# A change to a kernel

A Trainium2 kernel in Tile for eight cores. Each change is traced through the code before it is run; then its result is given, and at the end why.

## The inputs

From the reference program:

~~~python
kernel_name = 'mk_adaln_ffn_d1_seqx_r4_35b4e8'
~~~

The reference program's inputs, by name, type and shape, before any split over the cores:

~~~text
x: bfloat16 [128, 64, 1024]
cond_128: bfloat16 [128, 128]
L0_cond_W0: bfloat16 [128, 128]
L0_cond_b0: bfloat16 [128]
L0_cond_W1: bfloat16 [128, 128]
L0_cond_b1: bfloat16 [128]
L0_cond_W2: bfloat16 [128, 8]
L0_cond_b2: bfloat16 [8]
L0_cond_weight: bfloat16 [8, 64, 64, 1]
L0_cond_bias_k: bfloat16 [8, 64]
L0_ffn_W_base: bfloat16 [1024, 1024]
L0_ffn_b_base: bfloat16 [1024]
L0_ffn_W_router: bfloat16 [8, 1024]
L0_ffn_A: bfloat16 [8, 16, 1024]
L0_ffn_B: bfloat16 [8, 1024, 16]
~~~

## The kernel

This version passes the check below.

~~~python
from concourse import mybir
from concourse.libnrt import CoreAddress, logical_to_physical_core_id
from concourse.replica_groups import get_dma_mask_from_physical
BF = mybir.dt.bfloat16
F32 = mybir.dt.float32
U32 = mybir.dt.uint32
ACT = mybir.ActivationFunctionType
ALU = mybir.AluOpType
E = mybir.EngineType
AX = mybir.AxisListType
NT = 8
def input_shard_spec():
    eight = ("core_a", "core_b", "hbm")
    return {
        "x": (eight, None, None),
        "cond_128": (eight, None),
        "L0_ffn_W_base": (None, eight),
        "L0_ffn_W_router": (None, eight),
        "L0_ffn_A": (None, None, eight),
        "L0_ffn_B": (eight, None, None),
    }
def kernel(tc, ins, outs):
    nc = tc.nc
    x, out = ins["x"], outs[0]
    V, S, P, T = nc.vector, nc.scalar, nc.gpsimd, nc.tensor
    with tc.sbuf_pool(name="const", bufs=1) as cp, tc.sbuf_pool(name="work", bufs=2) as wp, \
            tc.psum_pool(name="psum", bufs=1) as pp:
        def ct(shape, dt, name):
            return cp.tile(shape, dt, name=name)
        def ps(shape, dt, tag, bufs):
            return pp.tile(shape, dt, tag=tag, bufs=bufs, name=tag)
        cond = ct([16, 128], BF, "cond")
        W0 = ct([128, 128], BF, "W0")
        W1 = ct([128, 128], BF, "W1")
        W2 = ct([128, 8], BF, "W2")
        b0 = ct([128, 1], BF, "b0")
        b1 = ct([128, 1], BF, "b1")
        b2 = ct([1, 8], BF, "b2")
        wk = ct([128, 4, 64], BF, "wk")
        bk = ct([8, 64], BF, "bk")
        bb = ct([128, 1024], BF, "bb")
        An = ct([128, 128], BF, "An")
        Rn = ct([8, 128], BF, "Rn")
        Bn = ct([128, 8, 16], BF, "Bn")
        Wn = ct([128, 2, 512], BF, "Wn")
        xt = [ct([128, 1024], BF, f"xt{i}") for i in range(NT)]
        sd = nc.sync.dma_start
        ad = nc.scalar.dma_start
        gd = nc.gpsimd.dma_start
        Wd = ins["L0_ffn_W_base"][:].rearrange("(c p j) k -> c p (j k)", c=2, p=128)
        def xload(t):
            sd(out=xt[t][:], in_=x[2 * t:2 * t + 2].rearrange("b i d -> (b i) d"))
        ident = ct([128, 128], BF, "ident")
        P.memset(ident[:], 1.0)
        P.affine_select(out=ident[:], in_=ident[:], pattern=[[-1, 128]], compare_op=ALU.is_equal,
                        fill=0.0, base=0, channel_multiplier=1)
        sd(out=cond[:], in_=ins["cond_128"][:, :])
        ad(out=W0[:], in_=ins["L0_cond_W0"][:, :])
        sd(out=Wn[:, 0], in_=Wd[0])
        ad(out=b0[:], in_=ins["L0_cond_b0"][:].unsqueeze(1))
        gd(out=An[:], in_=ins["L0_ffn_A"][:].rearrange("e r d -> (e r) d"))
        gd(out=Rn[:], in_=ins["L0_ffn_W_router"][:, :])
        sd(out=b1[:], in_=ins["L0_cond_b1"][:].unsqueeze(1))
        ad(out=W1[:], in_=ins["L0_cond_W1"][:, :])
        sd(out=W2[:], in_=ins["L0_cond_W2"][:, :])
        sd(out=Wn[:, 1], in_=Wd[1])
        gd(out=b2[:], in_=ins["L0_cond_b2"][:].unsqueeze(0))
        gd(out=wk[:], in_=ins["L0_cond_weight"][:].rearrange("k (g s) i c -> g k s (i c)", g=16))
        gd(out=bk[:], in_=ins["L0_cond_bias_k"][:, :])
        xload(0)
        sd(out=Bn[:], in_=ins["L0_ffn_B"][:].rearrange("e (p j) r -> (e p) j r", p=128))
        sd(out=bb[:], in_=ins["L0_ffn_b_base"][:].unsqueeze(0).to_broadcast([128, 1024]))
        for t in range(1, NT):
            xload(t)
        gmask = ct([128, 16], BF, "gmask")
        P.memset(gmask[:], 1.0)
        P.affine_select(out=gmask[:], in_=gmask[:], pattern=[[-8, 16]], compare_op=ALU.is_ge,
                        fill=0.0, base=0, channel_multiplier=1)
        P.affine_select(out=gmask[:], in_=gmask[:], pattern=[[8, 16]], compare_op=ALU.is_ge,
                        fill=0.0, base=7, channel_multiplier=-1)
        iota = ct([128, 8], F32, "iota")
        P.iota(iota[:], pattern=[[1, 8]], base=0, channel_multiplier=0,
               allow_small_or_imprecise_dtypes=True)
        ones = ct([8, 128], BF, "ones")
        V.memset(ones[:], 1.0)
        warm = ct([1, 1], F32, "warm")
        S.activation(warm[:], ones[0:1, 0:1], ACT.Gelu)
        wm = [ct([128, 648], BF, "wm0"), ct([128, 512], BF, "wm1")]
        WA = [ct([128, 8, 648], BF, "WA0"), ct([128, 8, 512], BF, "WA1")]
        bm = ct([16, 1024], BF, "bm")
        BT = ct([128, 1024], BF, "BT")
        recv = [ct([128, 7, 1024], BF, f"recv{t}") for t in range(NT)]
        bd = ct([128, NT, 64], BF, "bd")
        agb = ct([128, 16, 64], F32, "agb")
        zT, hw, hT, xb, op = {}, {}, {}, {}, {}
        osb = xt
        shared = [r[:] for r in recv] + [WA[0][:], WA[1][:], BT[:]]
        with tc.collective(replica_groups=[list(range(8))], shared_outs=shared, sems=19) as cc:
            cT = ps([128, 16], BF, "h", 1)
            T.transpose(cT[:], cond[:], ident[:16, :16])
            condT = ct([128, 16], BF, "condT")
            V.tensor_copy(condT[:], cT[:])
            h1p = ps([128, 16], F32, "h", 1)
            T.matmul(h1p[:], W0[:], condT[:], start=True, stop=True)
            h1 = ct([128, 16], BF, "h1")
            S.activation(h1[:], h1p[:], ACT.Gelu, bias=b0[:])
            def wtrans(c):
                tp = ps([128, 4, 128], BF, "o", 4)
                for j in range(4):
                    T.transpose(tp[:, j], Wn[:, c, j * 128:(j + 1) * 128], ident[:])
                V.tensor_copy(wm[c][:, :512].rearrange("k (p j) -> k p j", j=4),
                              tp[:].rearrange("k j p -> k p j"))
            wtrans(0)
            h2p = ps([128, 16], F32, "h", 1)
            T.matmul(h2p[:], W1[:], h1[:], start=True, stop=True)
            h2 = ct([128, 16], BF, "h2")
            S.activation(h2[:], h2p[:], ACT.Gelu, bias=b1[:])
            tp = ps([128, 136], BF, "o", 4)
            T.transpose(tp[:, :128], An[:], ident[:])
            T.transpose(tp[:, 128:], Rn[:], ident[:8, :8])
            V.tensor_copy(wm[0][:, 512:], tp[:])
            cc.remote_dma_broadcast_einops(WA[0][:], wm[0][:], remote_sem=cc.sems[0], repeat="R p f -> S p R f")
            lp = ps([16, 8], F32, "h", 1)
            T.matmul(lp[:], ones[0:1, :16], b2[:], start=True, stop=False)
            T.matmul(lp[:], h2[:], W2[:], start=False, stop=True)
            nm = ct([16, 1], F32, "nm")
            V.tensor_reduce(nm[:], lp[:], AX.X, ALU.max)
            dl = ct([16, 8], F32, "dl")
            V.tensor_scalar(dl[:], lp[:], nm[:], None, ALU.subtract)
            th = ct([16, 8], F32, "th")
            S.activation(th[:], dl[:], ACT.Tanh, scale=0.5)
            den = ct([16, 8], F32, "den")
            V.tensor_scalar(den[:], th[:], -1.0, 1.0, ALU.mult, ALU.add)
            V.reciprocal(den[:], den[:])
            ex = ct([16, 8], F32, "ex")
            sm = ct([16, 1], F32, "sm")
            V.scalar_tensor_tensor(ex[:], th[:], 1.0, den[:], ALU.add, ALU.mult, accum_out=sm[:])
            V.reciprocal(sm[:], sm[:])
            attr = ct([16, 16, 8], BF, "attr")
            V.tensor_scalar(attr[:], ex[:].unsqueeze(1).to_broadcast([16, 16, 8]), sm[:], None, ALU.mult)
            aT = ps([128, 16], F32, "h", 1)
            T.matmul(aT[:], attr[:].rearrange("b g k -> b (g k)"), ident[:16, :16], start=True, stop=True)
            attbd = ct([128, 16, 16], BF, "attbd")
            abk = ct([8, 16, 64], BF, "abk")
            def blend(lo, hi):
                n = hi - lo
                V.tensor_tensor(attbd[:, :, 2 * lo:2 * hi],
                                aT[:, 2 * lo:2 * hi].unsqueeze(1).to_broadcast([128, 16, 2 * n]),
                                gmask[:].unsqueeze(2).to_broadcast([128, 16, 2 * n]), ALU.mult)
                bp = ps([128, 4, 16, n], F32, "ht", 1)
                for s in range(4):
                    for h in range(2):
                        T.matmul(bp[h * 64:h * 64 + 64, s], wk[:, s],
                                 attbd[:].rearrange("p g (j h) -> p h g j", h=2)[:, h, :, lo:hi],
                                 start=True, stop=True)
                V.tensor_copy(bd[:, lo:hi].rearrange("p j (g s) -> p s g j", s=4), bp[:])
            def aggbias(lo, hi):
                n = hi - lo
                V.tensor_tensor(abk[:, 2 * lo:2 * hi], aT[:8, 2 * lo:2 * hi].unsqueeze(2).to_broadcast([8, 2 * n, 64]),
                                bk[:].unsqueeze(1).to_broadcast([8, 2 * n, 64]), ALU.mult)
                for a in range(2 * lo, 2 * hi, 8):
                    b = min(a + 8, 2 * hi)
                    gp = ps([128, b - a, 64], F32, "z", 2)
                    T.matmul(gp[:], ones[:], abk[:, a:b], start=True, stop=True)
                    S.copy(agb[:, a:b], gp[:])
            def conv(t):
                zT[t] = wp.tile([128, 8, 2, 64], BF, tag="zT", bufs=3, name="zT")
                zp = [ps([128, 8, 64], F32, "z", 2) for _ in range(2)]
                for k in range(8):
                    for b in range(2):
                        r = slice(b * 64, b * 64 + 64)
                        T.matmul(zp[b][:, k], xt[t][r, k * 128:(k + 1) * 128], bd[r, t], start=True, stop=True)
                for b in range(2):
                    V.tensor_tensor(zT[t][:, :, b], zp[b][:],
                                    agb[:, 2 * t + b].unsqueeze(1).to_broadcast([128, 8, 64]), ALU.add)
            def zk(t, k):
                return zT[t][:, k].rearrange("p b o -> p (b o)")
            def hpart(t):
                hp = ps([128, 136], F32, "h", 1)
                for k in range(8):
                    T.matmul(hp[:], zk(t, k), WA[0][:, k, 512:], start=(k == 0), stop=(k == 7))
                lg = hp[:, 128:136]
                mx = wp.tile([128, 8], F32, tag="mx", name="mx")
                V.max(mx[:], lg)
                ix = wp.tile([128, 8], U32, tag="ix", name="ix")
                V.max_index(ix[:], mx[:], lg)
                dd = wp.tile([128, 1], F32, tag="dd", name="dd")
                V.tensor_tensor(dd[:], mx[:, 0:1], mx[:, 1:2], ALU.subtract)
                tt = wp.tile([128, 1], F32, tag="tt", name="tt")
                S.activation(tt[:], dd[:], ACT.Tanh, scale=0.5)
                ixf = wp.tile([128, 2], F32, tag="ixf", name="ixf")
                V.tensor_copy(ixf[:], ix[:, :2])
                o2 = wp.tile([128, 8], F32, tag="o2", name="o2")
                V.tensor_scalar(o2[:], iota[:], ixf[:, 1:2], None, ALU.is_equal)
                su = wp.tile([128, 8], F32, tag="su", name="su")
                V.scalar_tensor_tensor(su[:], iota[:], ixf[:, 0:1], o2[:], ALU.is_equal, ALU.add)
                di = wp.tile([128, 8], F32, tag="di", name="di")
                V.scalar_tensor_tensor(di[:], iota[:], ixf[:, 0:1], o2[:], ALU.is_equal, ALU.subtract)
                c = wp.tile([128, 8], F32, tag="c", name="c")
                V.scalar_tensor_tensor(c[:], di[:], tt[:], su[:], ALU.mult, ALU.add)
                hw[t] = wp.tile([128, 8, 16], BF, tag="hw", name="hw")
                V.tensor_tensor(hw[t][:], hp[:, :128].rearrange("p (e r) -> p e r", r=16),
                                c[:].unsqueeze(2).to_broadcast([128, 8, 16]), ALU.mult)
            def hwT(t):
                htp = ps([128, 128], BF, "ht", 1)
                T.transpose(htp[:], hw[t][:].rearrange("p e r -> p (e r)"), ident[:])
                hT[t] = wp.tile([128, 128], BF, tag="hT", name="hT")
                S.copy(hT[t][:], htp[:])
            def xbias(t):
                xb[t] = wp.tile([128, 1024], F32, tag="xb", bufs=2, name="xb")
                P.tensor_tensor(xb[t][:], xt[t][:], bb[:], ALU.add)
            def main(t, c):
                op[t, c] = ps([128, 512], F32, "o", 4)
                for k in range(8):
                    T.matmul(op[t, c][:], zk(t, k), WA[c][:, k, :512], start=(k == 0), stop=False)
            def fin(t, c):
                s = slice(c * 512, (c + 1) * 512)
                T.matmul(op[t, c][:], hT[t][:], BT[:, s], start=False, stop=True)
                V.tensor_tensor(osb[t][:, s], op[t, c][:], xb[t][:, s], ALU.add)
            of = out[:].rearrange("(r c b) i d -> r c (b i) d", r=8, c=NT)
            wave = 3
            def send(t, c):
                nonlocal wave
                s = slice(c * 512, c * 512 + 512)
                for arm in tc.SwitchCoreId([E.Pool, E.SP], n=128):
                    rank = arm.logical % 8
                    root = arm.logical - rank
                    root_ph = logical_to_physical_core_id(root, 0)
                    if rank == 0:
                        tot = sum(bin(get_dma_mask_from_physical(
                            logical_to_physical_core_id(root + q, 0), root_ph)).count("1") for q in range(1, 8))
                        cc.wait_inc(cc.sems[wave], tot, acquire=[recv[t][:, :, s]])
                        sd(out=of[0, t][:, s], in_=osb[t][:, s])
                        sd(out=of[1:8, t][:, :, s].rearrange("r p d -> p r d"), in_=recv[t][:, :, s])
                    else:
                        dst = CoreAddress.from_physical(root_ph)
                        cc.remote_dma(recv[t][:, rank - 1, s], osb[t][:, s], remote_sem=cc.sems[wave],
                                      pid=dst.pnc, routing_id=dst.rid,
                                      dma_engine_mask=get_dma_mask_from_physical(arm.pa.phys, root_ph))
                wave += 1
            blend(0, 2)
            aggbias(0, 2)
            wtrans(1)
            cc.remote_dma_broadcast_einops(WA[1][:], wm[1][:], remote_sem=cc.sems[1], repeat="R p f -> S p R f")
            xbias(0)
            conv(0)
            tp = ps([16, 8, 128], BF, "o", 4)
            for j in range(8):
                T.transpose(tp[:, j], Bn[:, j], ident[:])
            S.copy(bm[:].rearrange("q (p j) -> q p j", j=8), tp[:].rearrange("q j p -> q p j"))
            cc.remote_dma_broadcast_einops(BT[:], bm[:], remote_sem=cc.sems[2], repeat="R q f -> S (R q) f")
            cc.wait_inc(cc.sems[0], 16, acquire=[WA[0][:]])
            hpart(0)
            main(0, 0)
            blend(2, NT)
            aggbias(2, NT)
            conv(1)
            hwT(0)
            cc.wait_inc(cc.sems[2], 16, acquire=[BT[:]])
            fin(0, 0)
            send(0, 0)
            hpart(1)
            xbias(1)
            cc.wait_inc(cc.sems[1], 16, acquire=[WA[1][:]])
            main(0, 1)
            fin(0, 1)
            send(0, 1)
            for t in range(1, NT):
                if t + 1 < NT:
                    conv(t + 1)
                    xbias(t + 1)
                hwT(t)
                main(t, 0)
                fin(t, 0)
                send(t, 0)
                if t + 1 < NT:
                    hpart(t + 1)
                main(t, 1)
                fin(t, 1)
                send(t, 1)
~~~

## The check

Each version is built for the chip and then run in the instruction-level simulator with its race detector on. The run must end, and the outputs must be finite and agree with the reference within bounds. A version can fail by a data race, a semaphore race, a deadlock, NaN or inf, wrong values, a read of memory that it has not written, or a refusal by the build. The simulator fills memory that was never written with NaN and refuses most reads of bytes that still belong to an earlier tile. Tile gives a tile its slot at its first write; tiles of one tag take their slots in the order in which the code first writes them, while other ready work may be reordered; a deadlock over slots is found when the kernel is built. The race detector takes semaphore waits and drains, with what follows from them, as order. Queue order serves between TensorE's matmuls and transposes, except in the row-tile case below; on another engine it does not order a compute instruction's write after an earlier compute instruction's read, whatever the distance. It also counts as data races, when nothing orders them, two engines on one PSUM bank and 32-partition quadrant, reads included; two matmuls from different row tiles of one tiling mode into one bank and quadrant; and two Pool instructions in which different Q7 cores both read or both write the same 16 partitions, the cores being counted from each operand's start partition. A wait on an engine's compute instruction covers its earlier compute instructions. Most reads of SBUF or PSUM bytes last written under another tensor's name are refused, padding included.

## Change 1, to the kernel above

~~~diff
--- before.py
+++ after.py
@@ -1,3 +1,4 @@
+from contextlib import ExitStack
 from concourse import mybir
 from concourse.libnrt import CoreAddress, logical_to_physical_core_id
 from concourse.replica_groups import get_dma_mask_from_physical
@@ -24,7 +25,7 @@
     x, out = ins["x"], outs[0]
     V, S, P, T = nc.vector, nc.scalar, nc.gpsimd, nc.tensor
     with tc.sbuf_pool(name="const", bufs=1) as cp, tc.sbuf_pool(name="work", bufs=2) as wp, \
-            tc.psum_pool(name="psum", bufs=1) as pp:
+            tc.psum_pool(name="psum", bufs=1) as pp, ExitStack() as order:
         def ct(shape, dt, name):
             return cp.tile(shape, dt, name=name)
         def ps(shape, dt, tag, bufs):
@@ -39,6 +40,7 @@
         wk = ct([128, 4, 64], BF, "wk")
         bk = ct([8, 64], BF, "bk")
         bb = ct([128, 1024], BF, "bb")
+        brow = ct([1, 1024], BF, "brow")
         An = ct([128, 128], BF, "An")
         Rn = ct([8, 128], BF, "Rn")
         Bn = ct([128, 8, 16], BF, "Bn")
@@ -49,42 +51,11 @@
         gd = nc.gpsimd.dma_start
         Wd = ins["L0_ffn_W_base"][:].rearrange("(c p j) k -> c p (j k)", c=2, p=128)
         def xload(t):
-            sd(out=xt[t][:], in_=x[2 * t:2 * t + 2].rearrange("b i d -> (b i) d"))
-        ident = ct([128, 128], BF, "ident")
-        P.memset(ident[:], 1.0)
-        P.affine_select(out=ident[:], in_=ident[:], pattern=[[-1, 128]], compare_op=ALU.is_equal,
-                        fill=0.0, base=0, channel_multiplier=1)
-        sd(out=cond[:], in_=ins["cond_128"][:, :])
-        ad(out=W0[:], in_=ins["L0_cond_W0"][:, :])
-        sd(out=Wn[:, 0], in_=Wd[0])
-        ad(out=b0[:], in_=ins["L0_cond_b0"][:].unsqueeze(1))
-        gd(out=An[:], in_=ins["L0_ffn_A"][:].rearrange("e r d -> (e r) d"))
-        gd(out=Rn[:], in_=ins["L0_ffn_W_router"][:, :])
-        sd(out=b1[:], in_=ins["L0_cond_b1"][:].unsqueeze(1))
-        ad(out=W1[:], in_=ins["L0_cond_W1"][:, :])
-        sd(out=W2[:], in_=ins["L0_cond_W2"][:, :])
-        sd(out=Wn[:, 1], in_=Wd[1])
-        gd(out=b2[:], in_=ins["L0_cond_b2"][:].unsqueeze(0))
-        gd(out=wk[:], in_=ins["L0_cond_weight"][:].rearrange("k (g s) i c -> g k s (i c)", g=16))
-        gd(out=bk[:], in_=ins["L0_cond_bias_k"][:, :])
-        xload(0)
-        sd(out=Bn[:], in_=ins["L0_ffn_B"][:].rearrange("e (p j) r -> (e p) j r", p=128))
-        sd(out=bb[:], in_=ins["L0_ffn_b_base"][:].unsqueeze(0).to_broadcast([128, 1024]))
-        for t in range(1, NT):
-            xload(t)
-        gmask = ct([128, 16], BF, "gmask")
-        P.memset(gmask[:], 1.0)
-        P.affine_select(out=gmask[:], in_=gmask[:], pattern=[[-8, 16]], compare_op=ALU.is_ge,
-                        fill=0.0, base=0, channel_multiplier=1)
-        P.affine_select(out=gmask[:], in_=gmask[:], pattern=[[8, 16]], compare_op=ALU.is_ge,
-                        fill=0.0, base=7, channel_multiplier=-1)
-        iota = ct([128, 8], F32, "iota")
-        P.iota(iota[:], pattern=[[1, 8]], base=0, channel_multiplier=0,
-               allow_small_or_imprecise_dtypes=True)
-        ones = ct([8, 128], BF, "ones")
-        V.memset(ones[:], 1.0)
-        warm = ct([1, 1], F32, "warm")
-        S.activation(warm[:], ones[0:1, 0:1], ACT.Gelu)
+            return sd(out=xt[t][:], in_=x[2 * t:2 * t + 2].rearrange("b i d -> (b i) d"))
+        def after(inst, earlier):
+            tc.add_manual_dep(inst.ins, earlier.ins.name,
+                              mybir.DependencyInfo(mybir.DependencyClass.Sync, mybir.DependencyReason.DATA),
+                              reason="keeps the load behind the exchange")
         wm = [ct([128, 648], BF, "wm0"), ct([128, 512], BF, "wm1")]
         WA = [ct([128, 8, 648], BF, "WA0"), ct([128, 8, 512], BF, "WA1")]
         bm = ct([16, 1024], BF, "bm")
@@ -96,6 +67,40 @@
         osb = xt
         shared = [r[:] for r in recv] + [WA[0][:], WA[1][:], BT[:]]
         with tc.collective(replica_groups=[list(range(8))], shared_outs=shared, sems=19) as cc:
+            order.enter_context(tc.manual_schedule())
+            ident = ct([128, 128], BF, "ident")
+            V.memset(ident[:], 1.0)
+            ones = ct([8, 128], BF, "ones")
+            V.memset(ones[:], 1.0)
+            warm = ct([1, 1], F32, "warm")
+            S.activation(warm[:], ones[0:1, 0:1], ACT.Gelu)
+            gd(out=b2[:], in_=ins["L0_cond_b2"][:].unsqueeze(0))
+            P.affine_select(out=ident[:], in_=ident[:], pattern=[[-1, 128]], compare_op=ALU.is_equal,
+                            fill=0.0, base=0, channel_multiplier=1)
+            gd(out=Rn[:], in_=ins["L0_ffn_W_router"][:, :])
+            gd(out=wk[:], in_=ins["L0_cond_weight"][:].rearrange("k (g s) i c -> g k s (i c)", g=16))
+            gd(out=bk[:], in_=ins["L0_cond_bias_k"][:, :])
+            sd(out=cond[:], in_=ins["cond_128"][:, :])
+            sd(out=W0[:], in_=ins["L0_cond_W0"][:, :])
+            sd(out=b0[:], in_=ins["L0_cond_b0"][:].unsqueeze(1))
+            sd(out=Wn[:, 0], in_=Wd[0])
+            sd(out=W1[:], in_=ins["L0_cond_W1"][:, :])
+            sd(out=b1[:], in_=ins["L0_cond_b1"][:].unsqueeze(1))
+            sd(out=An[:], in_=ins["L0_ffn_A"][:].rearrange("e r d -> (e r) d"))
+            sd(out=W2[:], in_=ins["L0_cond_W2"][:, :])
+            sd(out=Bn[:], in_=ins["L0_ffn_B"][:].rearrange("e (p j) r -> (e p) j r", p=128))
+            xload(0)
+            sd(out=Wn[:, 1], in_=Wd[1])
+            sd(out=brow[:], in_=ins["L0_ffn_b_base"][:].unsqueeze(0))
+            gmask = ct([128, 16], BF, "gmask")
+            P.memset(gmask[:], 1.0)
+            P.affine_select(out=gmask[:], in_=gmask[:], pattern=[[-8, 16]], compare_op=ALU.is_ge,
+                            fill=0.0, base=0, channel_multiplier=1)
+            P.affine_select(out=gmask[:], in_=gmask[:], pattern=[[8, 16]], compare_op=ALU.is_ge,
+                            fill=0.0, base=7, channel_multiplier=-1)
+            iota = ct([128, 8], F32, "iota")
+            P.iota(iota[:], pattern=[[1, 8]], base=0, channel_multiplier=0,
+                   allow_small_or_imprecise_dtypes=True)
             cT = ps([128, 16], BF, "h", 1)
             T.transpose(cT[:], cond[:], ident[:16, :16])
             condT = ct([128, 16], BF, "condT")
@@ -108,9 +113,12 @@
                 tp = ps([128, 4, 128], BF, "o", 4)
                 for j in range(4):
                     T.transpose(tp[:, j], Wn[:, c, j * 128:(j + 1) * 128], ident[:])
-                V.tensor_copy(wm[c][:, :512].rearrange("k (p j) -> k p j", j=4),
-                              tp[:].rearrange("k j p -> k p j"))
-            wtrans(0)
+                dst = wm[c][:, :512].rearrange("k (p j) -> k p j", j=4)
+                src = tp[:].rearrange("k j p -> k p j")
+                S.copy(dst[:, :, :2], src[:, :, :2])
+                return V.tensor_copy(dst[:, :, 2:], src[:, :, 2:])
+            w0done = wtrans(0)
+            after(xload(1), w0done)
             h2p = ps([128, 16], F32, "h", 1)
             T.matmul(h2p[:], W1[:], h1[:], start=True, stop=True)
             h2 = ct([128, 16], BF, "h2")
@@ -127,8 +135,13 @@
             V.tensor_reduce(nm[:], lp[:], AX.X, ALU.max)
             dl = ct([16, 8], F32, "dl")
             V.tensor_scalar(dl[:], lp[:], nm[:], None, ALU.subtract)
+            bm_ps = ps([16, 8, 128], BF, "o", 4)
+            for j in range(8):
+                T.transpose(bm_ps[:, j], Bn[:, j], ident[:])
             th = ct([16, 8], F32, "th")
             S.activation(th[:], dl[:], ACT.Tanh, scale=0.5)
+            S.copy(bm[:].rearrange("q (p j) -> q p j", j=8), bm_ps[:].rearrange("q j p -> q p j"))
+            cc.remote_dma_broadcast_einops(BT[:], bm[:], remote_sem=cc.sems[2], repeat="R q f -> S (R q) f")
             den = ct([16, 8], F32, "den")
             V.tensor_scalar(den[:], th[:], -1.0, 1.0, ALU.mult, ALU.add)
             V.reciprocal(den[:], den[:])
@@ -240,16 +253,17 @@
                 wave += 1
             blend(0, 2)
             aggbias(0, 2)
-            wtrans(1)
+            w1done = wtrans(1)
             cc.remote_dma_broadcast_einops(WA[1][:], wm[1][:], remote_sem=cc.sems[1], repeat="R p f -> S p R f")
+            for t in range(2, NT):
+                after(xload(t), w1done)
+            conv(0)
+            cc.wait_inc(cc.sems[0], 16, acquire=[WA[0][:]])
+            for c in range(2):
+                gp = ps([128, 512], F32, "o", 4)
+                T.matmul(gp[:], ones[0:1, :], brow[:, c * 512:(c + 1) * 512], start=True, stop=True)
+                S.copy(bb[:, c * 512:(c + 1) * 512], gp[:])
             xbias(0)
-            conv(0)
-            tp = ps([16, 8, 128], BF, "o", 4)
-            for j in range(8):
-                T.transpose(tp[:, j], Bn[:, j], ident[:])
-            S.copy(bm[:].rearrange("q (p j) -> q p j", j=8), tp[:].rearrange("q j p -> q p j"))
-            cc.remote_dma_broadcast_einops(BT[:], bm[:], remote_sem=cc.sems[2], repeat="R q f -> S (R q) f")
-            cc.wait_inc(cc.sems[0], 16, acquire=[WA[0][:]])
             hpart(0)
             main(0, 0)
             blend(2, NT)
@@ -259,12 +273,13 @@
             cc.wait_inc(cc.sems[2], 16, acquire=[BT[:]])
             fin(0, 0)
             send(0, 0)
+            cc.wait_inc(cc.sems[1], 16, acquire=[WA[1][:]])
+            xbias(1)
             hpart(1)
-            xbias(1)
-            cc.wait_inc(cc.sems[1], 16, acquire=[WA[1][:]])
             main(0, 1)
             fin(0, 1)
             send(0, 1)
+            order.close()
             for t in range(1, NT):
                 if t + 1 < NT:
                     conv(t + 1)
~~~

### Trace

1. The diff, hunk by hunk.
 - `ExitStack() as order` is added to the `with` line.
 - `brow` [1, 1024] BF is new in `const`.
 - `xload` now returns its instruction, and `after` adds a Sync manual dependency. The loads, masks and `iota` leave this place.
 - Inside the collective, `order.enter_context(tc.manual_schedule())` opens. The loads follow in a new order, `ident` is filled by `V.memset`, and `bb` is no longer loaded by DMA.
 - `wtrans` splits its copy between S and V and returns the V copy. `xload(1)` hangs on it.
 - `bm_ps` (tag "o") and the BT broadcast (`sems[2]`) move ahead of the softmax tail.
 - `xload(2..7)` hang on `w1done`. `conv(0)` and the `sems[0]` wait move ahead of `xbias(0)`. `bb` is made by two matmuls through tag "o".
 - The `sems[1]` wait and `xbias(1)` go before `hpart(1)`. `order.close()` stands after `send(0, 1)`.

2. Moved constants. `V.memset(ident[:], 1.0)` is followed by `P.affine_select` in place on the same tile, so Tile orders the two engines by a semaphore. `ones` is written before `warm` reads it. `gmask` and `iota` are written before `blend(0, 2)` and `hpart(0)`. Every reader finds its bytes written under the same name.

3. New bias path. `brow` is loaded by `sd`, and `T.matmul(gp[:], ones[0:1, :], brow[:, c * 512:(c + 1) * 512], ...)` has K = 1, M = 128, N = 512, which is 2048 bytes of fp32 and exactly one bank. `S.copy(bb[:, ...], gp[:])` fills columns 0..511 and then 512..1023. `xbias(0)` reads `bb` afterwards. Both operands start at partition 0, and ScalarE may read PSUM. The path gives the same values as the broadcast load, so it is legal.

4. `wtrans` split. `dst[:, :, :2]` and `dst[:, :, 2:]` cover j = 0..3 without overlap. S and V both read one bank of `tp`. Is that a PSUM collision? The Trainium skill's PSUM page makes two engines reading one bank and quadrant a collision, but Tile's bank tracker serializes same-bank pairs of two engines within a tensor. That closes it.

5. Manual dependencies. `xload(1)` waits for the V copy of `wtrans(0)`. That copy needs `Wn[:, 0]` and `ident`; the `Wn[:, 0]` load is earlier on SP, so no loop arises. `xload(2..7)` wait for `w1done`, which needs `Wn[:, 1]`, also queued earlier on SP. `send` comes later on SP. This closes too.

6. PSUM tag "o", four slots, in first-write order: `wtrans(0)` slot 0, the An/Rn `tp` slot 1, `bm_ps` slot 2 ([16, 8, 128] BF, 2048 bytes, one bank), `wtrans(1)` slot 3, `gp` c=0 slot 0, `gp` c=1 slot 1, `op[0,0]` slot 2, `op[0,1]` slot 3. Every earlier holder has its last reader before the new first write in program order. Total banks are 1 + 4 + 1 + 2 = 8, as before.

7. PSUM tag "h", one slot: `cT`, `h1p`, `h2p`, `lp`, `aT`, `hp` of t=0, `hp` of t=1. `cT` ends at the `condT` copy, `h1p` at the `h1` activation, `h2p` at the `h2` activation and `lp` at `dl`, each ahead of the next first write. Where does `aT` end? It is read in `blend` by `aT[:, 2 * lo:2 * hi].unsqueeze(1)...` and in `aggbias` by `aT[:8, 2 * lo:2 * hi]...`. The calls are `blend(0, 2)`, `aggbias(0, 2)`, then later `blend(2, NT)` and `aggbias(2, NT)`. Its last reads are columns 4..15 in those last two.

8. The new order of the code around that point:
 - `hpart(0)`
 - `main(0, 0)`
 - `blend(2, NT)`
 - `aggbias(2, NT)`

 `hpart(0)` opens with `hp = ps([128, 136], F32, "h", 1)` and eight matmuls into it. With one slot, `hp` can have its bank only after `aT` is released, and a release depends on all accessors of the tile. So the first `hp` matmul must come after the V instructions of `blend(2, NT)` and `aggbias(2, NT)`, which the code places later.

9. Did this order stand before? Yes: `hpart(0)` preceded `blend(2, NT)` there too. The scheduler was then free: `hp` waited for its slot while the ready multiplies of `blend(2, NT)` and `aggbias(2, NT)` were moved ahead, after which `aT` was released. First writes within a tag keep code order, while other ready work may be reordered. That freedom is what made the code legal.

10. With `tc.manual_schedule()` in force from the collective's start until `order.close()`, this stretch is to be issued as written. On V, `V.max(mx[:], lg)` of `hpart(0)` precedes the `attbd` multiply of `blend(2, NT)`. `V.max` waits for the `hp` matmuls; these wait for the release of `aT`; the release waits for the multiply; and the multiply sits behind `V.max` in V's FIFO queue. On TensorE the `blend(2, NT)` matmuls are likewise behind the `hp` matmuls. The cycle is closed and needs no unlucky timing. The body of `manual_schedule` is not printed; its name, the variable `order` and the hand-placed instructions all point to program order.

11. Remaining places. Tag "ht": `bp` n=2, `bp` n=6 (4·16·6·4 = 1536 bytes), `htp`; each is read out before the next. Tag "z", two slots: `gp`, then the two `zp` of `conv(0)`, with readers in order. `xb` has two slots: t=0 and t=1 coexist. On rank 0 `send(0, 0)` waits for the peers' data, and the peers need only broadcasts already issued. `sems[0..2]` still receive one broadcast each, with a wait of 16 before the acquired tile is read. No second fault appears.

12. Weighing. The operands, values, semaphores and space of the change hold. The one-slot "h" tag does not: `hp` of t=0 is written before the last readers of `aT`, and the manual order removes the reordering that resolved it. A slot deadlock of this kind is expected to be found when the kernel is built, before any simulated instruction. The forecast is a deadlock; the remaining doubt is whether the manual schedule still lets blocked instructions be overtaken.

Verdict before the run: it deadlocks (chance of passing: 8 in 100).

### Result

The version deadlocked.

~~~text
concourse.bass_interp.DeadlockException: Deadlock detected!
Tile h_293 (needed by I-294, InstMatmult from kernel.py::194) is waiting for a slot of tag 'h' (without tag= or offset=, a tile's tag is its name) of pool 'psum' (bufs=1); all of that tag's slots are held by h_230.
If the tiles on a line above must be live at the same time, raise bufs= for their tag or give some of them another tag.
Core 0, ins I-295, InstMatmult from kernel.py::194 deadlocked waiting for instruction I-294, InstMatmult from kernel.py::194 to start in instruction I-295
Core 0, ins I-296, InstMatmult from kernel.py::194 deadlocked waiting for instruction I-295, InstMatmult from kernel.py::194 to start in instruction I-296
Core 0, ins I-303, InstMax from kernel.py::197 deadlocked waiting for instruction I-301, InstMatmult from kernel.py::194 to complete in instruction I-303
Core 0, ins I-305, InstMaxIndex from kernel.py::199 deadlocked waiting for instruction I-303, InstMax from kernel.py::197 to complete in instruction I-305
Core 0, ins I-305, InstMaxIndex from kernel.py::199 deadlocked waiting for instruction I-301, InstMatmult from kernels/tile_own_e
~~~

## Trying a fix

Steps 7, 8 and 10 found this: `h_293` is `hp` of `hpart(0)`, `h_230` is `aT`. I-294 to I-301 are `hp`'s eight matmuls; I-303 is `V.max`, I-305 `V.max_index`. `aT`'s last readers must precede `hpart(0)`; all eight PSUM banks are taken, so a second "h" slot has no room.

~~~diff
--- before.py
+++ after.py
@@ -265,8 +265,8 @@
                 S.copy(bb[:, c * 512:(c + 1) * 512], gp[:])
             xbias(0)
+            blend(2, NT)
+            aggbias(2, NT)
             hpart(0)
             main(0, 0)
-            blend(2, NT)
-            aggbias(2, NT)
             conv(1)
             hwT(0)
~~~

With `blend(2, NT)` and `aggbias(2, NT)` ahead of `hpart(0)`, every reader of `aT` is issued before the first `hp` matmul, so the slot is released. They need only `wk`, `bk`, `gmask`, `ones` and `aT`. PSUM stays at 8 banks; tags "ht", "z" and "o" keep their first-write order. The remaining risk is a second fault hidden by the build failure, around the manual dependencies or the `send` arms. A pass is likely. Chance of passing: 82 in 100.

The patched version passed the check.

The pass confirms that, with one "h" slot under the manual schedule, the written order made the deadlock. In this patch both calls moved, because both read `aT` and a release depends on all accessors of the tile. The patched version was not run on a chip. The patch cures the fault and keeps the whole change. It gives up issuing the `hpart(0)` and `main(0, 0)` matmuls ahead of those of `blend(2, NT)` and `aggbias(2, NT)`.

## Why change 1 failed

The deciding rule: a one-slot tag passes to its next tile only after the old tile's last reader, and inside `tc.manual_schedule()` that reader must not stand on its engine behind an instruction that waits for the next tile, as the `attbd` multiply stood behind `V.max`. The slot half comes from the check's rules and the message. The other half follows from the runs: the late readers of `aT` need nothing from `hp` and still were not issued ahead of it, and writing them first let the version pass. Before the change the free scheduler could move them ahead.

On a chip. The build stops while the instructions are being ordered, so no program exists and nothing reaches a chip.

The trace in hindsight. Steps 7 to 10 decided it: one slot for "h", late readers of `aT`, and `V.max` queued ahead of the `attbd` multiply. Step 10 rested on a guess, because the body of `manual_schedule` is not printed. The first result settles that doubt, which step 12 also kept open: blocked instructions were not overtaken.

The bank count of 8 in step 6 and the 1536 bytes of `bp` in step 11 recount correctly. Step 11 expected no second fault, and the patched version, which passed with only the order of the calls changed, showed none.

To carry over. When a stretch of a Tile kernel is put under a manual schedule, check for each tag, whatever its number of slots, that no reader of an old tile stands on its engine behind an instruction that waits for the tile that takes its slot. Outside loops, `If` and blocks, writing all accesses of the old tile before that tile's first write is a sure way. An order that the free scheduler used to repair can become a deadlock.
